# Tensor-engine warm-up matmuls ahead of the first pass of the graph layer

A Trainium2 kernel in raw Bass, reviewed for correctness before it was run.

## The reference

~~~python
import numpy as np
import jax
import jax.numpy as jnp
def _softmax(x, axis=-1):
    return jax.nn.softmax(x, axis=axis)
def _gelu(x):
    return jax.nn.gelu(x, approximate=True)
def _silu(x):
    return jax.nn.silu(x)
def _sigmoid(x):
    return jax.nn.sigmoid(x)
def _layernorm(x, axis=-1, eps=1e-05):
    m = jnp.mean(x, axis=axis, keepdims=True)
    v = jnp.var(x, axis=axis, keepdims=True)
    return (x - m) / jnp.sqrt(v + eps)
def _scatter_add(tgt, idx, src, axis=0):
    return tgt.at[idx].add(src)
def _segment_sum(src, seg, n):
    return jax.ops.segment_sum(src, seg, n)
kernel_name = 'mk_adj_preln_d1_adj_r2_f6f162'
def setup_inputs(seed: int=0):
    np.random.seed(seed)
    _w = jnp.asarray
    def _rec_inputs():
        import jax
        import jax.numpy as jnp
        _gk = jax.random.key(seed)
        x = 7.22e-05 + 1 * jax.random.normal(jax.random.fold_in(_gk, 1), (1354, 512), jnp.float32)
        _a = jax.random.bernoulli(jax.random.fold_in(_gk, 2), 0.00295421, (1354, 1354))
        _a = jnp.logical_or(_a, jnp.swapaxes(_a, -1, -2))
        _a = jnp.logical_or(_a, jnp.eye(1354, dtype=bool))
        _af = _a.astype(jnp.float32)
        _d = jnp.maximum(_af.sum(-1), 1.0) ** (-0.5)
        _af = _af * _d[..., :, None] * _d[..., None, :]
        adj = _af
        return (x, adj)
    x, adj = _rec_inputs()
    def _L0_gnn_setup():
        import jax, jax.numpy as jnp
        import numpy as np
        N = 4096
        D = 512
        def adjacent_mat(adj):
            adj = adj + jnp.eye(adj.shape[0], dtype=adj.dtype)
            deg = jnp.sum(adj, axis=1)
            dinv = jnp.where(deg > 0, deg ** (-0.5), 0.0).astype(adj.dtype)
            return dinv[:, None] * adj * dinv[None, :]
        key = jax.random.key(seed)
        k1, k2 = jax.random.split(key)
        x = jax.random.normal(k1, (N, D), dtype=jnp.float32)
        Coefficient2 = 1e-08 * jnp.ones((N, N), dtype=jnp.float32)
        A = jax.random.uniform(k2, (N, N), dtype=jnp.float32)
        return {'x': x, 'Coefficient2': Coefficient2, 'A': A}
    _L0_gnn_all = _L0_gnn_setup()
    _L0_gnn_in = {k: v for k, v in _L0_gnn_all.items() if k in ()}
    del _L0_gnn_all
    return {'x': x, 'adj': adj}
def reference(x, adj):
    import jax
    import jax.numpy as jnp
    def _L0_gnn_ref(x, Coefficient2, A):
        import jax, jax.numpy as jnp
        import numpy as np
        N = 4096
        D = 512
        def adjacent_mat(adj):
            adj = adj + jnp.eye(adj.shape[0], dtype=adj.dtype)
            deg = jnp.sum(adj, axis=1)
            dinv = jnp.where(deg > 0, deg ** (-0.5), 0.0).astype(adj.dtype)
            return dinv[:, None] * adj * dinv[None, :]
        A_c = jax.lax.stop_gradient(A)
        adj = adjacent_mat((A_c + A_c.T) * 0.5)
        y = Coefficient2 @ adj
        y = y @ x
        return y
    h = jnp.maximum(_layernorm(x, axis=-1), 0.0)
    x = x + _L0_gnn_ref(h, adj, adj)
    return x
_drawn_inputs = setup_inputs
def setup_inputs(seed=0):
    import zlib
    import numpy as np
    out = dict(_drawn_inputs(seed))
    spreads = {}
    factors = {}
    for name, (base, spread) in spreads.items():
        noise = np.random.default_rng([zlib.crc32(name.encode()), seed]).standard_normal(out[name].shape)
        drawn = base * np.exp(spread * noise) if base else spread * noise
        out[name] = jnp.asarray(drawn.astype(out[name].dtype))
    for name, factor in factors.items():
        out[name] = (out[name] * factor).astype(out[name].dtype)
    return out
~~~

## The kernel before

This version passed the check below.

~~~python
import concourse.bass as bass
from concourse import mybir
from contextlib import ExitStack
P = 128
def graph_layer(nc: bass.Bass, x: bass.AP, A: bass.AP, AT_in: bass.AP, out: bass.AP):
    f32 = mybir.dt.float32
    f32r = mybir.dt.float32r
    ALU = mybir.AluOpType
    ACT = mybir.ActivationFunctionType
    N, D = out.shape
    NB = -(-N // P)
    FULL = NB - 1
    TAIL = N - FULL * P
    DUP = P - TAIL
    MIX = 3 * TAIL - P
    YROWS = A.shape[0] - NB * P
    X, Y = FULL, NB
    T64 = 64
    LO = 8
    LOC = LO * P
    HIC = N - LOC
    SECOND = [*range(LO, NB - 2), NB - 1, NB - 2]
    AROWS = 6
    XBUFS = 3
    SLOTS = 3
    EPS = 1e-5
    TINY = 1.1754943508222875e-38
    FIRST_CUTS = ((0, 512), (512, LOC), (LOC, N))
    def rows_of(b):
        return YROWS if b == Y else P
    def cols_of(i):
        return TAIL if i == NB - 1 else P
    ctx = ExitStack()
    with ctx:
        def sb(name, shape, dt):
            return ctx.enter_context(nc.sbuf_tensor(name, shape, dt))
        def sem(name):
            return ctx.enter_context(nc.semaphore(name))
        def next_offset():
            return -(-nc.sbuf_base // 32) * 32
        def at(name, shape, dt, offset):
            return nc.alloc_sbuf_tensor_at(name, shape, dt, offset=offset)
        z_at = next_offset()
        sb("zone_z", [P, NB * 2 * D], f32)
        g_at = next_offset()
        sb("zone_g", [P, NB * 2 * D], f32)
        S = at("S", [P, AROWS, N], f32, z_at)
        x_at = z_at + -(-AROWS * N * 4 // 32) * 32
        x_in = at("x_in", [P, XBUFS, D], f32, x_at)
        xr = at("xr", [P, XBUFS, D], f32, x_at + XBUFS * D * 4)
        z = at("z", [P, NB, 2, D], f32r, z_at)
        g = at("g", [P, NB, 2, D], f32r, g_at)
        x_res = at("x_res", [P, NB, D], f32, g_at)
        y_out = at("y_out", [P, NB, D], f32, g_at + NB * D * 4)
        AT = sb("AT", [P, NB + 1, N], f32)
        S_hi = sb("S_hi", [P, NB + 1, HIC], f32)
        ring = sb("ring", [P, SLOTS, 2, NB * P], f32r)
        rest_tail = sb("rest_tail", [P, D], f32r)
        eye2 = sb("eye2", [P, P], f32)
        eye2_x = sb("eye2_x", [P, TAIL], f32)
        eye2_y = sb("eye2_y", [P, TAIL], f32)
        minus_rests = sb("minus_rests", [P, 1], f32)
        dup_rows = sb("dup_rows", [P, 1], f32)
        head_sign = sb("head_sign", [P, 1], f32)
        neg_half = sb("neg_half", [P, 2], f32)
        x_sum = sb("x_sum", [P, NB + 1], f32)
        minus_mean = sb("minus_mean", [P, NB + 1], f32)
        squares = sb("squares", [P, NB + 1], f32)
        part_sums = sb("part_sums", [P, 3], f32)
        row_sum = sb("row_sum", [P, NB + 1], f32)
        base = sb("base", [P, NB + 1, 2], f32)
        power = sb("power", [P, NB + 1, 2], f32)
        d_scale = sb("d_scale", [P, NB + 1], f32)
        g_scale = sb("g_scale", [P, NB + 1], f32)
        bank = [ctx.enter_context(nc.psum_tensor(f"bank{b}", [P, D], f32)) for b in range(8)]
        load_first = [sem(f"load_first{j}") for j in range(len(FIRST_CUTS))]
        load_row = [sem(f"load_row{b}") for b in range(1, NB + 1)]
        load_x = [sem(f"load_x{b}") for b in range(NB + 1)]
        res_done = sem("res_done")
        tail_z_done = sem("tail_z_done")
        out_done = sem("out_done")
        zeroed = sem("zeroed")
        eye_ready = sem("eye_ready")
        tail_eyes_ready = sem("tail_eyes_ready")
        masks_set = sem("masks_set")
        masks_ready = sem("masks_ready")
        diag_added = sem("diag_added")
        row_summed = sem("row_summed")
        row_total = sem("row_total")
        degree_ready = sem("degree_ready")
        x_summed = sem("x_summed")
        mean_ready = sem("mean_ready")
        squares_ready = sem("squares_ready")
        var_ready = sem("var_ready")
        power_ready = sem("power_ready")
        d_ready = sem("d_ready")
        scale_ready = sem("scale_ready")
        xr_ready = sem("xr_ready")
        g_head = sem("g_head")
        g_scaled = sem("g_scaled")
        g_ready = sem("g_ready")
        hi_copied = sem("hi_copied")
        heads = sem("heads")
        rests = sem("rests")
        chunk_used = sem("chunk_used")
        bank_done = sem("bank_done")
        z_head = sem("z_head")
        drained = sem("drained")
        C_SECOND = FULL + 1
        C_THIRD = C_SECOND + len(SECOND)
        NCHUNKS = C_THIRD + NB
        def wait_slot(engine, c):
            before = c - SLOTS
            if before == FULL:
                engine.wait_ge(bank_done, LO)
            elif before >= 0:
                engine.wait_ge(chunk_used, before + 1 if before < FULL else before)
        def column(c):
            if c < C_THIRD:
                i = SECOND[c - C_SECOND]
                return S_hi, (i - LO) * P, cols_of(i)
            return AT, (c - C_THIRD) * P, cols_of(c - C_THIRD)
        block = ctx.enter_context(nc.Block())
        @block.sync
        def _(sp):
            def fetch_x(b):
                r = rows_of(b)
                if b >= XBUFS:
                    sp.wait_ge(xr_ready, b - XBUFS + 1)
                sp.dma_start(x_in[0:r, b % XBUFS, :], x[b * P:b * P + r, :]).then_inc(load_x[b], 16)
            fetch_x(0)
            for j, (c0, c1) in enumerate(FIRST_CUTS):
                sp.dma_start(AT[:, 0, c0:c1], AT_in[0:P, c0:c1]).then_inc(load_first[j], 16)
                sp.dma_start(S[:, 0, c0:c1], A[0:P, c0:c1]).then_inc(load_first[j], 16)
            for b in range(1, NB + 1):
                r = rows_of(b)
                fetch_x(b)
                sp.dma_start(AT[0:r, b, :], AT_in[b * P:b * P + r, :]).then_inc(load_row[b - 1], 16)
                if b >= AROWS:
                    sp.wait_ge(rests, b - AROWS + 1)
                    sp.wait_ge(hi_copied, b - AROWS + 1)
                sp.dma_start(S[0:r, b % AROWS, :], A[b * P:b * P + r, :]).then_inc(load_row[b - 1], 16)
            sp.wait_ge(drained, LO + SECOND.index(NB - 1) + 1)
            sp.dma_start(z[TAIL:P, X, 0, :].bitcast(f32), rest_tail[0:DUP, :].bitcast(f32)).then_inc(tail_z_done, 16)
            sp.dma_start(z[TAIL:MIX, X, 1, :].bitcast(f32),
                         rest_tail[DUP:TAIL, :].bitcast(f32)).then_inc(tail_z_done, 16)
            sp.wait_ge(chunk_used, C_THIRD - 1)
            sp.dma_start(x_res[:, 0:FULL, :], x[0:FULL * P, :].rearrange("(k p) d -> p k d", p=P)
                         ).then_inc(res_done, 16)
            sp.dma_start(x_res[:, FULL, :], x[FULL * P:NB * P, :]).then_inc(res_done, 16)
            for m in range(FULL):
                sp.wait_ge(drained, NB + m + 1)
                sp.dma_start(out[m * P:(m + 1) * P, :], y_out[:, m, :]).then_inc(out_done, 16)
            sp.wait_ge(drained, 2 * NB)
            for p0, p1 in ((0, T64), (T64, TAIL)):
                sp.dma_start(out[FULL * P + p0:FULL * P + p1, :], y_out[p0:p1, FULL, :]).then_inc(out_done, 16)
            sp.wait_ge(out_done, (NB + 1) * 16)
        @block.gpsimd
        def _(pool):
            nc.gpsimd.memset(eye2[:], 0.0).then_inc(zeroed, 1)
            nc.gpsimd.memset(neg_half[:], -0.5)
            pool.wait_ge(zeroed, 1)
            nc.gpsimd.affine_select(out=eye2[:], in_=eye2[:], compare_op=ALU.not_equal, fill=2.0, base=0,
                                    pattern=[[-1, P]], channel_multiplier=1).then_inc(eye_ready, 1)
            def add_diagonal(b):
                r = rows_of(b)
                if b == 0:
                    pool.wait_ge(eye_ready, 1)
                    pool.wait_ge(load_first[0], 32)
                else:
                    pool.wait_ge(load_row[b - 1], 32)
                if b < FULL:
                    blocks, eye = S[:, b % AROWS, b * P:(b + 1) * P], eye2[:, :]
                else:
                    pool.wait_ge(tail_eyes_ready, 4)
                    blocks, eye = S[0:r, b % AROWS, FULL * P:N], (eye2_x if b == X else eye2_y)[0:r, :]
                nc.gpsimd.tensor_tensor(blocks, blocks, eye, ALU.add).then_inc(diag_added, 1)
            def powers(b):
                r = rows_of(b)
                pool.wait_ge(squares_ready, b + 1)
                nc.gpsimd.tensor_scalar(base[0:r, b, 0:1], squares[0:r, b:b + 1], 1.0 / D, EPS,
                                        ALU.mult, ALU.add).then_inc(var_ready, 1)
                pool.wait_ge(var_ready, b + 1)
                pool.wait_ge(degree_ready, b + 1)
                nc.gpsimd.tensor_tensor(power[0:r, b, :], base[0:r, b, :], neg_half[0:r, :],
                                        ALU.pow).then_inc(power_ready, 1)
            def tail_masks():
                nc.gpsimd.memset(eye2_x[:], 0.0).then_inc(masks_set, 1)
                nc.gpsimd.memset(eye2_y[:], 0.0).then_inc(masks_set, 1)
                nc.gpsimd.memset(minus_rests[:], -1.0).then_inc(masks_set, 1)
                nc.gpsimd.memset(dup_rows[:], 1.0).then_inc(masks_set, 1)
                nc.gpsimd.memset(head_sign[:], -1.0).then_inc(masks_set, 1)
                pool.wait_ge(masks_set, 5)
                nc.gpsimd.affine_select(out=eye2_x[:], in_=eye2_x[:], compare_op=ALU.not_equal, fill=2.0, base=0,
                                        pattern=[[-1, TAIL]], channel_multiplier=1).then_inc(tail_eyes_ready, 1)
                nc.gpsimd.affine_select(out=eye2_y[:], in_=eye2_y[:], compare_op=ALU.not_equal, fill=2.0, base=0,
                                        pattern=[[-1, TAIL]], channel_multiplier=1).then_inc(tail_eyes_ready, 1)
                nc.gpsimd.affine_select(out=minus_rests[:], in_=minus_rests[:], compare_op=ALU.is_gt, fill=0.0,
                                        base=TAIL, pattern=[[0, 1]], channel_multiplier=-1).then_inc(masks_ready, 1)
                nc.gpsimd.affine_select(out=dup_rows[:], in_=dup_rows[:], compare_op=ALU.is_ge, fill=0.0,
                                        base=-TAIL, pattern=[[0, 1]], channel_multiplier=1).then_inc(masks_ready, 1)
                nc.gpsimd.affine_select(out=head_sign[:], in_=head_sign[:], compare_op=ALU.is_ge, fill=1.0,
                                        base=-TAIL, pattern=[[0, 1]], channel_multiplier=1).then_inc(masks_ready, 1)
                pool.wait_ge(tail_eyes_ready, 2)
                nc.gpsimd.affine_select(out=eye2_x[:], in_=eye2_x[:], compare_op=ALU.not_equal, fill=2.0, base=-TAIL,
                                        pattern=[[-1, TAIL]], channel_multiplier=1).then_inc(tail_eyes_ready, 1)
                nc.gpsimd.affine_select(out=eye2_y[:, DUP:TAIL], in_=eye2_y[:, DUP:TAIL], compare_op=ALU.not_equal,
                                        fill=2.0, base=-TAIL, pattern=[[-1, TAIL - DUP]],
                                        channel_multiplier=1).then_inc(tail_eyes_ready, 1)
            add_diagonal(0)
            powers(0)
            add_diagonal(1)
            powers(1)
            add_diagonal(2)
            tail_masks()
            for b in range(2, NB + 1):
                if b + 1 <= NB:
                    add_diagonal(b + 1)
                powers(b)
        @block.scalar
        def _(act):
            def x_moments(b):
                r = rows_of(b)
                if b >= XBUFS:
                    act.wait_ge(g_ready, b - XBUFS + 1)
                act.wait_ge(load_x[b], 16)
                nc.scalar.activation(xr[0:r, b % XBUFS, :], x_in[0:r, b % XBUFS, :], ACT.Copy,
                                     accum_out=x_sum[0:r, b:b + 1]).then_inc(x_summed, 1)
                act.wait_ge(x_summed, b + 1)
                nc.scalar.mul(minus_mean[0:r, b:b + 1], x_sum[0:r, b:b + 1], -1.0 / D).then_inc(mean_ready, 1)
            def x_centre(b):
                r = rows_of(b)
                act.wait_ge(mean_ready, b + 1)
                nc.scalar.activation(xr[0:r, b % XBUFS, :], x_in[0:r, b % XBUFS, :], ACT.Square,
                                     bias=minus_mean[0:r, b:b + 1],
                                     accum_out=squares[0:r, b:b + 1]).then_inc(squares_ready, 1)
                act.wait_ge(squares_ready, b + 1)
                nc.scalar.activation(xr[0:r, b % XBUFS, :], x_in[0:r, b % XBUFS, :], ACT.Relu,
                                     bias=minus_mean[0:r, b:b + 1]).then_inc(xr_ready, 1)
            def head_row(k):
                wait_slot(act, k)
                act.wait_ge(row_summed, k + 3)
                nc.scalar.copy(ring[:, k % SLOTS, 0, 0:LOC], S[:, k % AROWS, 0:LOC]).then_inc(heads, 1)
            def copy_hi(b):
                r = rows_of(b)
                act.wait_ge(row_summed, b + 3)
                nc.scalar.copy(S_hi[0:r, b, :], S[0:r, b % AROWS, LOC:N]).then_inc(hi_copied, 1)
            def scale_g(b):
                r = rows_of(b)
                act.wait_ge(scale_ready, b + 1)
                act.wait_ge(xr_ready, b + 1)
                nc.scalar.activation(g[0:r, min(b, FULL), b - min(b, FULL), :], xr[0:r, b % XBUFS, :], ACT.Copy,
                                     scale=g_scale[0:r, b:b + 1]).then_inc(g_head, 1)
            def head_column(c):
                source, c0, cols = column(c)
                wait_slot(act, c)
                v = ring[:, c % SLOTS, 0, :].rearrange("p (k c) -> p k c", c=P)
                nc.scalar.copy(v[:, :, 0:cols], source[:, 0:NB, c0:c0 + cols]).then_inc(heads, 1)
            def z_evac(i, src):
                r = cols_of(i)
                for part in (0,) if i < FULL else (0, 1):
                    nc.scalar.activation(z[0:r, i, part, :], src[0:r, :], ACT.Copy,
                                         scale=d_scale[0:r, i:i + 1]).then_inc(z_head, 1)
            x_moments(0)
            x_centre(0)
            head_row(0)
            scale_g(0)
            copy_hi(0)
            x_moments(1)
            x_centre(1)
            for n in range(1, FULL):
                head_row(n)
                copy_hi(n)
                x_moments(n + 1)
                scale_g(n)
                x_centre(n + 1)
            head_row(X)
            copy_hi(X)
            x_moments(Y)
            x_centre(Y)
            scale_g(X)
            copy_hi(Y)
            scale_g(Y)
            act.wait_ge(hi_copied, NB + 1)
            head_column(C_SECOND)
            head_column(C_SECOND + 1)
            act.wait_ge(rests, FULL + 1)
            act.wait_ge(g_ready, NB + 1)
            for i in range(LO):
                act.wait_ge(bank_done, i + 1)
                z_evac(i, bank[i])
            head_column(C_SECOND + 2)
            for s, i in enumerate(SECOND):
                act.wait_ge(chunk_used, C_SECOND + s)
                z_evac(i, bank[s])
                head_column(C_THIRD + s)
            for m in range(len(SECOND), NB):
                head_column(C_THIRD + m)
        @block.vector
        def _(dve):
            def add_first_rows():
                for j, (c0, c1) in enumerate(FIRST_CUTS):
                    dve.wait_ge(load_first[j], 32)
                    if j == 0:
                        dve.wait_ge(diag_added, 1)
                    nc.vector.scalar_tensor_tensor(out=S[:, 0, c0:c1], in0=S[:, 0, c0:c1], scalar=1.0,
                                                   in1=AT[:, 0, c0:c1], op0=ALU.mult, op1=ALU.add,
                                                   accum_out=part_sums[:, j:j + 1]).then_inc(row_summed, 1)
                dve.wait_ge(row_summed, 3)
                nc.vector.reduce_sum(row_sum[:, 0:1], part_sums[:, :], mybir.AxisListType.X).then_inc(row_total, 1)
                dve.wait_ge(row_total, 1)
            def add_rows(b):
                r = rows_of(b)
                dve.wait_ge(load_row[b - 1], 32)
                dve.wait_ge(diag_added, b + 1)
                nc.vector.scalar_tensor_tensor(out=S[0:r, b % AROWS, :], in0=S[0:r, b % AROWS, :], scalar=1.0,
                                               in1=AT[0:r, b, :], op0=ALU.mult, op1=ALU.add,
                                               accum_out=row_sum[0:r, b:b + 1]).then_inc(row_summed, 1)
                dve.wait_ge(row_summed, b + 3)
            def degree(b):
                r = rows_of(b)
                nc.vector.tensor_scalar(base[0:r, b, 1:2], row_sum[0:r, b:b + 1], 0.5, TINY,
                                        ALU.mult, ALU.max).then_inc(degree_ready, 1)
            def scales(b):
                r = rows_of(b)
                dve.wait_ge(power_ready, b + 1)
                nc.vector.scalar_tensor_tensor(out=d_scale[0:r, b:b + 1], in0=row_sum[0:r, b:b + 1], scalar=0.0,
                                               in1=power[0:r, b, 1:2], op0=ALU.is_gt, op1=ALU.mult
                                               ).then_inc(d_ready, 1)
                dve.wait_ge(d_ready, b + 1)
                nc.vector.tensor_scalar(g_scale[0:r, b:b + 1], d_scale[0:r, b:b + 1], 0.5, power[0:r, b, 0:1],
                                        ALU.mult, ALU.mult).then_inc(scale_ready, 1)
            def rest_row(k):
                dve.wait_ge(heads, k + 1)
                nc.vector.tensor_tensor(ring[:, k % SLOTS, 1, 0:LOC], S[:, k % AROWS, 0:LOC],
                                        ring[:, k % SLOTS, 0, 0:LOC].bitcast(f32), ALU.subtract).then_inc(rests, 1)
            def mixed_tail(dst, head, source):
                return nc.vector.scalar_tensor_tensor(out=dst, in0=head, scalar=minus_rests[0:MIX, :], in1=source,
                                                      op0=ALU.mult, op1=ALU.add)
            def rest_tail_row():
                dve.wait_ge(heads, X + 1)
                dve.wait_ge(masks_ready, 3)
                mixed_tail(ring[0:MIX, X % SLOTS, 1, 0:LOC], ring[0:MIX, X % SLOTS, 0, 0:LOC].bitcast(f32),
                           S[0:MIX, Y % AROWS, 0:LOC]).then_inc(rests, 1)
            def rest_g(b):
                dve.wait_ge(g_head, b + 1)
                nc.vector.scalar_tensor_tensor(out=g[:, b, 1, :], in0=xr[:, b % XBUFS, :],
                                               scalar=g_scale[:, b:b + 1], in1=g[:, b, 0, :].bitcast(f32),
                                               op0=ALU.mult, op1=ALU.subtract).then_inc(g_ready, 1)
            def tail_g(b):
                r = rows_of(b)
                part = b - X
                dve.wait_ge(g_head, b + 1)
                dve.wait_ge(scale_ready, b + 1)
                nc.vector.tensor_scalar(xr[0:r, b % XBUFS, :], xr[0:r, b % XBUFS, :], g_scale[0:r, b:b + 1],
                                        dup_rows[0:r, :], ALU.mult, ALU.mult).then_inc(g_scaled, 1)
                dve.wait_ge(g_scaled, part + 1)
                nc.vector.scalar_tensor_tensor(out=g[0:r, FULL, part, :], in0=g[0:r, FULL, part, :].bitcast(f32),
                                               scalar=head_sign[0:r, :], in1=xr[0:r, b % XBUFS, :],
                                               op0=ALU.mult, op1=ALU.add).then_inc(g_ready, 1)
            def rest_column(c):
                source, c0, cols = column(c)
                dve.wait_ge(heads, c + 1)
                v = ring[:, c % SLOTS, :, :].rearrange("p t (k c) -> p t k c", c=P)
                nc.vector.tensor_tensor(v[:, 1, 0:FULL, 0:cols], source[:, 0:FULL, c0:c0 + cols],
                                        v[:, 0, 0:FULL, 0:cols].bitcast(f32), ALU.subtract)
                mixed_tail(v[0:MIX, 1, FULL, 0:cols], v[0:MIX, 0, FULL, 0:cols].bitcast(f32),
                           source[0:MIX, Y, c0:c0 + cols]).then_inc(rests, 1)
            def z_rest(i, src, so_far):
                r = cols_of(i)
                dst = z[0:r, i, 1, :] if i < FULL else rest_tail[0:r, :]
                dve.wait_ge(z_head, so_far)
                nc.vector.scalar_tensor_tensor(out=dst, in0=src[0:r, :], scalar=d_scale[0:r, i:i + 1],
                                               in1=z[0:r, i, 0, :].bitcast(f32), op0=ALU.mult,
                                               op1=ALU.subtract).then_inc(drained, 1)
            def result(m):
                r = cols_of(m)
                dve.wait_ge(chunk_used, C_THIRD + m)
                nc.vector.tensor_tensor(y_out[0:r, m, :], bank[(3 + m) % 8][0:r, :], x_res[0:r, m, :],
                                        ALU.add).then_inc(drained, 1)
            add_first_rows()
            degree(0)
            rest_row(0)
            scales(0)
            rest_g(0)
            for n in range(1, FULL):
                add_rows(n)
                degree(n)
                if n > 1:
                    rest_g(n - 1)
                rest_row(n)
                scales(n)
            add_rows(X)
            degree(X)
            rest_g(FULL - 1)
            add_rows(Y)
            degree(Y)
            rest_tail_row()
            scales(X)
            scales(Y)
            tail_g(X)
            tail_g(Y)
            dve.wait_ge(hi_copied, NB + 1)
            rest_column(C_SECOND)
            rest_column(C_SECOND + 1)
            for i in range(LO):
                z_rest(i, bank[i], i + 1)
            rest_column(C_SECOND + 2)
            so_far = LO
            for s, i in enumerate(SECOND):
                so_far += 1 if i < FULL else 2
                z_rest(i, bank[s], so_far)
                rest_column(C_THIRD + s)
            dve.wait_ge(res_done, 32)
            for m in range(NB):
                result(m)
                if m + len(SECOND) < NB:
                    rest_column(C_THIRD + m + len(SECOND))
        @block.tensor
        def _(pe):
            def product(dst, c, at_col, m, rhs, r, parts, first, final):
                stationary = ring[0:r, c % SLOTS, parts[0], at_col:at_col + m]
                return nc.tensor.matmul(dst, stationary, rhs[0:r, parts[1], :], start=first, stop=final)
            def step(k):
                pe.wait_ge(heads, k + 1)
                pe.wait_ge(g_head, k + 1)
                for parts in ((0, 0), (1, 0), (0, 1)):
                    if parts == (1, 0):
                        pe.wait_ge(rests, k + 1)
                    if parts == (0, 1):
                        pe.wait_ge(g_ready, k + 1)
                    for i in range(LO):
                        last = product(bank[i][:, :], k, i * P, P, g[:, k], P, parts, k == 0 and parts == (0, 0),
                                       False)
                last.then_inc(chunk_used, 1)
            def tail_step():
                pe.wait_ge(rests, X + 1)
                pe.wait_ge(g_ready, NB + 1)
                for i in range(LO):
                    product(bank[i][:, :], X, i * P, P, g[:, FULL], P, (0, 0), False, False)
                    product(bank[i][:, :], X, i * P, P, g[:, FULL], MIX, (1, 1), False, True).then_inc(bank_done, 1)
            def output(c, dst, m, operand, order):
                pe.wait_ge(rests, c + 1)
                for at_k, k in enumerate(order):
                    if c == C_THIRD and k == LO:
                        pe.wait_ge(drained, LO + 1)
                    if c == C_THIRD and k == FULL - 1:
                        pe.wait_ge(drained, NB)
                    if c == C_THIRD and k == FULL:
                        pe.wait_ge(tail_z_done, 32)
                    ways = ((0, 0), (0, 1), (1, 0)) if k < FULL else ((0, 0), (1, 1))
                    for parts in ways:
                        last = product(dst, c, k * P, m, operand[:, k], MIX if parts == (1, 1) else P, parts,
                                       at_k == 0 and parts == (0, 0), at_k == NB - 1 and parts == ways[-1])
                last.then_inc(chunk_used, 1)
            for k in range(FULL):
                step(k)
            tail_step()
            for s, i in enumerate(SECOND):
                pe.wait_ge(drained, s + 1)
                output(C_SECOND + s, bank[s][0:cols_of(i), :], cols_of(i), g, range(NB))
            pe.wait_ge(drained, LO)
            for m in range(NB):
                if m + 4 > LO:
                    pe.wait_ge(drained, m + 4)
                order = [*range(FULL - 1), FULL, FULL - 1] if m == 0 else range(NB)
                output(C_THIRD + m, bank[(3 + m) % 8][0:cols_of(m), :], cols_of(m), z, order)
def kernel(x, adj):
    import numpy as np
    import concourse.bacc as bacc
    from concourse.bass_utils import run_bass_kernel_spmd
    nc = bacc.Bacc("TRN2", target_bir_lowering=False, num_devices=1)
    x = np.ascontiguousarray(x)
    adj = np.ascontiguousarray(adj)
    n = x.shape[0]
    full = n // P * P
    tail = n - full
    order = np.concatenate([np.arange(n), full + np.arange(P - tail), full + np.arange(tail),
                            full + np.arange(P - tail, tail)])
    def blocks(a):
        return np.ascontiguousarray(np.pad(a[order], ((0, -len(order) % 32), (0, 0))))
    arrays, args = {}, []
    for name, a in (("x", blocks(x)), ("adj", blocks(adj)), ("adj_t", blocks(adj.T))):
        arrays[f"in_{name}_dram"] = a
        args.append(nc.dram_tensor(f"in_{name}_dram", a.shape, mybir.dt.from_np(a.dtype), kind="ExternalInput").ap())
    args.append(nc.dram_tensor("out_dram", x.shape, mybir.dt.float32, kind="ExternalOutput").ap())
    graph_layer(nc, *args)
    r = run_bass_kernel_spmd(nc, [arrays], core_ids=[0])
    return r.results[0]["out_dram"]
~~~

## The change

The TensorEngine's clock is gated to half rate until it has been busy for a few microseconds, and at the start of this kernel it only waits for the first rows to load and be split. The change uses that idle time for 32 dummy 128x128x512 matmuls, so that the real products start at the full clock. VectorE fills the not-yet-used block `g[:, FULL, 0, :]` with ones, and the dummy results go to `bank[LO - 1]`. The first real matmul on that bank opens its group with `start=True`, so the dummy sums are discarded.

~~~diff
--- before.py
+++ after.py
@@ -22,8 +22,9 @@
     SECOND = [*range(LO, NB - 2), NB - 1, NB - 2]
     AROWS = 6
     XBUFS = 3
     SLOTS = 3
+    WARM = 32
     EPS = 1e-5
     TINY = 1.1754943508222875e-38
     FIRST_CUTS = ((0, 512), (512, LOC), (LOC, N))
     def rows_of(b):
@@ -78,8 +79,9 @@
         load_x = [sem(f"load_x{b}") for b in range(NB + 1)]
         res_done = sem("res_done")
         tail_z_done = sem("tail_z_done")
         out_done = sem("out_done")
+        warm_ready = sem("warm_ready")
         zeroed = sem("zeroed")
         eye_ready = sem("eye_ready")
         tail_eyes_ready = sem("tail_eyes_ready")
         masks_set = sem("masks_set")
@@ -377,8 +379,9 @@
                 r = cols_of(m)
                 dve.wait_ge(chunk_used, C_THIRD + m)
                 nc.vector.tensor_tensor(y_out[0:r, m, :], bank[(3 + m) % 8][0:r, :], x_res[0:r, m, :],
                                         ALU.add).then_inc(drained, 1)
+            nc.vector.memset(g[:, FULL, 0, :].bitcast(f32), 1.0).then_inc(warm_ready, 1)
             add_first_rows()
             degree(0)
             rest_row(0)
             scales(0)
@@ -452,8 +455,11 @@
                     for parts in ways:
                         last = product(dst, c, k * P, m, operand[:, k], MIX if parts == (1, 1) else P, parts,
                                        at_k == 0 and parts == (0, 0), at_k == NB - 1 and parts == ways[-1])
                 last.then_inc(chunk_used, 1)
+            pe.wait_ge(warm_ready, 1)
+            for _ in range(WARM):
+                nc.tensor.matmul(bank[LO - 1][:, :], g[:, FULL, 0, 0:P], g[:, FULL, 0, :], start=True, stop=True)
             for k in range(FULL):
                 step(k)
             tail_step()
             for s, i in enumerate(SECOND):
~~~

## The check

The check is the build for the chip, then a run in the instruction-level simulator with its race detector on. The run must end, and the outputs must be finite and agree with the reference within bounds. The ways it can end:

A. it passes
B. a data race: two accesses to the same memory (SBUF, PSUM or DRAM) that nothing orders, a PSUM bank conflict among them
C. a semaphore race: a wait that different increments can meet, or an increment or clear that is not ordered with a wait and can change what the wait sees
D. deadlock or hang: instructions wait on each other for ever, whether the build finds the cycle, the simulator stops, or the run times out
E. NaN or inf turns up in an output or on the way
F. wrong values: finite, but they differ from the reference by more than the check allows
G. a read of memory that was never written or still holds another tile's data, or an access out of bounds
H. the build refuses the kernel: no space, an operand or instruction that the hardware rules do not allow, or a check of the builder such as low-precision accumulation
I. the chip stops the program with an error

## The review, before the run

Sizes: N=1354, NB=11, FULL=X=10, TAIL=74, MIX=94, YROWS=96, LO=8. The change adds one VectorE memset, one semaphore and 32 matmuls into bank 7.

**Bank 7 contents.** Each warm matmul has `start=True, stop=True` and covers all 128 partitions and 512 fp32 columns, so it overwrites and closes its own group. Then `step(0)` reaches i=7 with parts (0,0), where `k == 0 and parts == (0, 0)` gives `start=True`. The PSUM page of the Trainium skill says such a matmul clears the written-bits over the bank and the written quadrants, then overwrites. Output (128x512) and zero region match exactly, so no dummy sum survives. The dummy value is 128, finite.

**Bank 7 access order.** Only PE touches it until `act.wait_ge(bank_done, i + 1)` with i=7, at the end of the first pass. Warm and real matmuls are ordered by PE program order. The old kernel already needs that order for back-to-back accumulation in `tail_step`. No ACT or DVE access to PSUM is near the warm-up.

**`g[:, FULL, 0, :]`, read after write.** The memset covers 128 partitions and all 512 columns. The matmuls read `0:P` and the whole row of that same block. `pe.wait_ge(warm_ready, 1)` orders them, so nothing unwritten is read.

**`g[:, FULL, 0, :]`, reuse.** This is the place to work out. ACT overwrites the block in `scale_g(X)`, which writes part `b - min(b, FULL)` = 0 of block 10. `scale_g(X)` names no wait on the warm matmuls. However, `head_row(X)` precedes it on ACT and calls `wait_slot(act, 10)`. There `before` = 7, so ACT waits for `chunk_used` >= 8. The eighth increment comes from the last matmul of `step(7)`, behind all 32 warm ones on PE. The write-after-read is closed.

The same chain (memset, `warm_ready`, PE, `chunk_used`, ACT) orders memset against ACT's write. `tail_g(X)` comes later still, after `g_head` >= 11.

**Overlays.** The block lies at byte 40960 of zone g. `x_res` ends at 22528. `y_out[:, 9, :]` starts at exactly 40960, but `result(9)` waits for `chunk_used >= C_THIRD + 9`, far later. S, `x_in` and `xr` live in zone z.

**Semaphores and deadlock.** `warm_ready` has one increment and one wait for 1. The memset is the first VectorE instruction and waits for nothing, so PE always gets past. No other count changes: the warm matmuls increment neither `chunk_used` nor `bank_done`. About 57 semaphores are in use, of the 256 on the core, of which some are reserved.

**Operand legality.** Both matmul operands are f32r, as in `product`, with shape 128x128 by 128x512, one bank wide. The memset goes through `.bitcast(f32)`, an access form already used on g. 1.0 has no low mantissa bits, so f32r rounding cannot alter it. Loop variable `_` is local and harmless.

**Least trust.** The memset writes block g as f32 while a matmul reads it as f32r. Every engine-written matmul operand in the old kernel has an f32r output. A builder check that an f32r operand's producer must write f32r would refuse this. Against that, the old kernel already feeds z to matmuls after a DMA that writes it through `.bitcast(f32)`, and it built. That is a DMA and not an engine instruction, so the precedent is not complete.

**Numerics.** No real operand or accumulation order changes.

Chances: A 80%, B 4%, C 1%, D 1%, E 1%, F 2%, G 1%, H 9%, I 1%.

Forecast: A.

## The result

The version passed the check. It also gave the right result on a Trainium2 chip.

## An earlier try

An earlier version of this change failed with a data race:

~~~text
RaceCondition: Single-core race (core 0)
WRITE(ring) without proper synchronization with prior op READ(ring) which is PE instruction #26, but this WRITE is only synchronized with PE instructions through #0.
Prior Instruction I-806 :  PE Matmult out=[dt.float32@bank7_set:[[512, 128], [1, 512]]] in=[dt.float32r@ring_set+5760:[[8448, 128], [1, 512]], dt.float32r@ring_set+5632:[[8448, 128], [1, 128]]] start_tensor_calc=True stop_tensor_calc=True tile_size=(128, 128) tile_position=(0, 0) 
Current Instruction I-310 : ACT TensorCopy wait:S[row_summed]>=5 out=[dt.float32r@ring_set+5632:[[8448, 128], [1, 1024]]] in=[dt.float32@S_49_set+2708:[[8124, 128], [1, 1024]]]  update:S[heads]++1
~~~

From that version to this one:

~~~diff
--- before.py
+++ after.py
@@ -23,7 +23,7 @@
     AROWS = 6
     XBUFS = 3
     SLOTS = 3
-    WARM = 26
+    WARM = 32
     EPS = 1e-5
     TINY = 1.1754943508222875e-38
     FIRST_CUTS = ((0, 512), (512, LOC), (LOC, N))
@@ -380,7 +380,7 @@
                 dve.wait_ge(chunk_used, C_THIRD + m)
                 nc.vector.tensor_tensor(y_out[0:r, m, :], bank[(3 + m) % 8][0:r, :], x_res[0:r, m, :],
                                         ALU.add).then_inc(drained, 1)
-            nc.vector.memset(ring[:, SLOTS - 1, 0, 0:P + D].bitcast(f32), 1.0).then_inc(warm_ready, 1)
+            nc.vector.memset(g[:, FULL, 0, :].bitcast(f32), 1.0).then_inc(warm_ready, 1)
             add_first_rows()
             degree(0)
             rest_row(0)
@@ -458,8 +458,7 @@
                 last.then_inc(chunk_used, 1)
             pe.wait_ge(warm_ready, 1)
             for _ in range(WARM):
-                nc.tensor.matmul(bank[LO - 1][:, :], ring[:, SLOTS - 1, 0, 0:P], ring[:, SLOTS - 1, 0, P:P + D],
-                                 start=True, stop=True)
+                nc.tensor.matmul(bank[LO - 1][:, :], g[:, FULL, 0, 0:P], g[:, FULL, 0, :], start=True, stop=True)
             for k in range(FULL):
                 step(k)
             tail_step()
~~~

## Which parts matter

Each of these was run through the same check:

- the change without its part at lines 381 to 381 (from `add_first_rows()`) of the kernel before: deadlocked ("DeadlockException: Deadlock detected! / simulate(): machine quiescent with 44 timeline(s) still parked — deadlock: /   core 0 I-216: parked on SemWait { wait: SyncWait { sync_type: semaphore, id: 141, ant_name: Some("squares_ready"), wait_mode: sem_ge_imm, wait_value: Some(5), wait_reg: None }, receive_overhead_ns: 35 }")
- the change without its part at lines 456 to 456 (from `for k in range(FULL):`) of the kernel before: passed the check

## Why

**Scratch block against its next writer.** The warm matmuls read `g[:, FULL, 0, :]`. ACT is the next to write it, in `scale_g(X)`, which has no wait that names the warm matmuls. The order comes from earlier on ACT. `head_row(X)` calls `wait_slot(act, 10)`, where `before` is 7, so ACT waits for `chunk_used` to reach 8. That increment belongs to `step(7)`, behind every warm matmul on PE. An earlier wait already suffices: `head_row(3)` waits for `chunk_used` 1, given at the end of `step(0)`.

**The earlier try decides this point.** It used ring slot `SLOTS - 1` = 2 as scratch. The reported writer waits for `row_summed` >= 5 and writes at offset 5632. Since `head_row(k)` waits for k + 3, and slot 2 starts at 2 x 2 x 1408 = 5632, this is `head_row(2)`. For it, `before` is -1, so neither branch of `wait_slot` waits. ACT could overwrite the slot while a warm matmul read it, hence "only synchronized with PE instructions through #0". Every ring slot has an unguarded first use.

By the same count, `g` blocks 0 to 2 would be bad scratch, because `scale_g(2)` comes before ACT's first wait on PE. Not run. `WARM` also went from 26 to 32 between the tries, but that count enters no wait.

**Memset before the matmuls.** `.then_inc(warm_ready, 1)` and `pe.wait_ge(warm_ready, 1)` order the write before the reads. Removing only the memset line, with its increment, deadlocked. The PE wait stands before `step(0)`, so `chunk_used` never rises. On ACT, `head_row(3)` waits for `chunk_used` 1 and stands before `x_centre(4)`, which would give the fifth `squares_ready`. On Pool, `powers(4)` waits for that fifth increment, which matches the parked wait for 5. So Pool waits for ACT, ACT for PE, and PE for an increment that no line makes. Dropping only the PE wait was not run.

**Memset against ACT's later write.** This is ordered through PE, and also directly: ACT waits on `row_summed` and `scale_ready`, which VectorE raises after the memset. With the PE part removed the check passed, so the path through `warm_ready` is not needed for this order, and the memset alone did no harm in the check.

**Bank 7.** The warm matmuls leave 128 in every element. In `step(0)`, `k == 0 and parts == (0, 0)` gives `start=True` over the same 128 x 512 output, so the group overwrites. With that start missing, the dummy value could be added to the real sum; not run. Nothing but PE touches the bank until `act.wait_ge(bank_done, i + 1)`.

**Overlay.** `y_out[:, 9, :]` starts at byte 40960 of the zone, exactly where the scratch block lies. `result(9)` waits for `chunk_used` at `C_THIRD + 9`, long after.

**Operand type.** A memset through `.bitcast(f32)` that feeds an f32r matmul was accepted here. The earlier try had the same pairing and reached the simulator.

**Not settled.** No timing is shown, so whether 32 matmuls bring the array to full clock before `step(0)`, or save any time, is open.

## On a chip

The result says this version gave the right result on a Trainium2 chip, so correctness there was observed for that run. What a pass leaves open is the purpose of the change: the TensorE page of the Trainium skill says the clock is released only after about 3.4 µs of activity and drops again after an idle window, and no timing is shown. Nothing shown tells what the earlier try's race would have done on the chip.

## The review in hindsight

The forecast was right. The deciding step was to see that `scale_g(X)` names no wait on the warm matmuls and then to compute `before` = 7 in `wait_slot(act, 10)`. The same computation for slot 2 gives -1, which is exactly the race of the earlier try.

One sentence was loose. The review called `.bitcast(f32)` "an access form already used on g". In the old kernel it appears on `g` only in inputs such as `in1=g[:, b, 0, :].bitcast(f32)`, never as an engine output. The "Least trust" paragraph did admit that the precedent was incomplete, and the 9% on H fits that doubt. The builder accepted the memset.

The review gave the memset's order against ACT only as the chain through PE. The run without the PE part shows that the path through `warm_ready` is not needed: ACT also waits on increments that VectorE raises after the memset.

## What to carry to other kernels

When dummy work borrows a buffer before its first real use, find the first real writer and compute its wait with actual numbers. A ring's slot guard usually skips the first lap, so a slot that looks free may have nothing to hold its writer back. Check whether the block's first writer already sits behind a wait that the borrowing engine meets only after its last borrowed read; the fill itself must also be ordered before the first borrowed read, here by `warm_ready`. If the borrowed resource is a PSUM bank, check that the first real matmul there has the start flag over the same region.
